# A change to a kernel

A Trainium2 kernel in raw Bass. Each change is traced through the code before it is run; then its result is given, and at the end why.

## The inputs

The reference program's inputs, by name, type and shape:

~~~text
L0_attn_x: float32 [16, 256, 128]
L0_attn_in_proj_w: float32 [512, 128]
L0_attn_conv_w: float32 [256, 1, 4]
L0_attn_conv_b: float32 [256]
L0_attn_x_proj_w: float32 [40, 256]
L0_attn_dt_proj_w: float32 [256, 8]
L0_attn_dt_proj_b: float32 [256]
L0_attn_A_log: float32 [256, 16]
L0_attn_D: float32 [256]
L0_attn_out_proj_w: float32 [128, 256]
L0_attn_ln1_g: float32 [128]
L0_attn_ln1_b: float32 [128]
L0_attn_ln2_g: float32 [128]
L0_attn_ln2_b: float32 [128]
L0_attn_ffn_w1: float32 [512, 128]
L0_attn_ffn_b1: float32 [512]
L0_attn_ffn_w2: float32 [128, 512]
L0_attn_ffn_b2: float32 [128]
L0_ffn_Wg: float32 [8, 128, 512]
L0_ffn_Wu: float32 [8, 128, 512]
L0_ffn_Wd: float32 [8, 512, 128]
~~~

## The kernel

This version passes the check below. Parts that the changes do not touch are left out, as marked.

~~~python
from contextlib import ExitStack
import concourse.bass as bass
from concourse import mybir
F32 = mybir.dt.float32
F32R = mybir.dt.float32r
ALU = mybir.AluOpType
ACT = mybir.ActivationFunctionType
P = 128
EPS = 1e-5
DMA = 16
PACK = {}
_at = 0
# ... lines 13 to 17 left out
def build(nc, x, packed, win, xproj, dtproj, wout, w1, w2, ffn_b2, wg, wu, wd, out):
    B, L, DM = x.shape
    NE, _, FF = wg.shape
    NS = 16
    TOK = 512
    NCH = B * L // TOK
    NJ = TOK // P
    NB = TOK // L
    DI = win.shape[1] // 2
    NT = DI // P
# ... lines 28 to 38 stand in the diff
    DT0 = 2 * BC
    XP = DT0 + DTR
    x_view = x.rearrange("(c b) (h p) d -> c p (b h) d", b=NB, p=P)
    out_view = out.rearrange("(c b) (h p) d -> c p (b h) d", b=NB, p=P)
    with ExitStack() as ctx:
        def sb(name, shape, dt=F32):
            return ctx.enter_context(nc.sbuf_tensor(name, shape, dt))
        def ps(name, shape):
            return ctx.enter_context(nc.psum_tensor(name, shape, F32))
        def sem(name):
            return ctx.enter_context(nc.semaphore(name))
        par = sb("par", [P, PACKED])
        a_neg = sb("a_neg", [P, NT, NS])
        win_sb = sb("win_sb", [P, 2 * DI])
        xproj_sb = sb("xproj_sb", [P, NT, XP])
        dtproj_sb = sb("dtproj_sb", [XP, DI])
        wout_sb = sb("wout_sb", [P, NT, DM])
        w1_sb = sb("w1_sb", [P, FFT * P])
        w2_sb = sb("w2_sb", [P, FFT, DM])
        b2_rows = sb("b2_rows", [P, DM])
        wg_hi = sb("wg_hi", [P, NE, FF], F32R)
        wg_lo = sb("wg_lo", [P, NE, FF], F32R)
# ... lines 61 to 74 stand in the diff
        bcdt = sb("bcdt", [XP, TOK])
# ... lines 76 to 81 stand in the diff
        dA = sb("dA", [P, DA_RING, NT, NB, L])
# ... lines 83 to 101 stand in the diff
        ve = sb("ve", [P, 4, NJ])
        rstd = sb("rstd", [P, 4, NJ])
        ps_g = ps("ps_g", [P, GU_RING, TOK])
        ps_u = ps("ps_u", [P, GU_RING, TOK])
        ps_y = ps("ps_y", [P, TOK])
        ps_b = ps("ps_b", [P, TOK])
        ps_c = ps("ps_c", [P, TOK])
        ps_m = ps("ps_m", [P, TOK])
        def col(name, k=0):
# ... lines 111 to 117 stand in the diff
        ln_var = [sem(f"ln_var{k}") for k in range(4)]
        ln_rstd = [sem(f"ln_rstd{k}") for k in range(4)]
        ln_done = [sem(f"ln_done{k}") for k in range(4)]
        aggr_held = sem("aggr_held")
        m_full, m_free = sem("m_full"), sem("m_free")
        xi_ready = sem("xi_ready")
        conv_taps = sem("conv_taps")
        xc_ready = sem("xc_ready")
        sp_abs = sem("sp_abs")
        sp_exps = sem("sp_exps")
        sp_logs = sem("sp_logs")
# ... lines 129 to 135 stand in the diff
        y_begun = sem("y_begun")
        y2_ready = sem("y2_ready")
        x1_ready = sem("x1_ready")
        x_hi_ready = sem("x_hi_ready")
        gu_full, silu_ready, hm_ready, down_done = (
            sem("gu_full"), sem("silu_ready"), sem("hm_ready"), sem("down_done"))
        yT_ready = sem("yT_ready")
        def wait(eng, s, value):
            if not (isinstance(value, int) and value <= 0):
# ... lines 145 to 155 stand in the diff
            before = sum(has(j, off) for j in range(-1, i) for _, _, off in M_USES)
            names = [n for _, n, off in M_USES if has(i, off)]
            return before + names.index(name) + 1
        ITER = list(range(-1, NCH + 2))
        def pipeline(eng, body):
            for i in ITER:
                if i < LOOP0 or i >= LOOP1:
                    body(i)
                elif i == LOOP0:
# ... lines 165 to 170 stand in the diff
            sp.dma_start(xf[:, :, :], x_view[0, :, :, :]).then_inc(xf_loaded, DMA)
            sp.dma_start(par[:, :], packed).then_inc(par_loaded, DMA)
            sp.dma_start(win_sb[:, :], win).then_inc(small_loaded, DMA)
            sp.dma_start(xproj_sb[:, :, :], xproj.rearrange("(k p) n -> p k n", p=P)).then_inc(small_loaded, DMA)
            sp.dma_start(dtproj_sb[DT0:XP, :], dtproj).then_inc(small_loaded, DMA)
            sp.dma_start(wout_sb[:, :, :], wout.rearrange("(k p) n -> p k n", p=P)).then_inc(small_loaded, DMA)
            sp.dma_start(w1_sb[:, :], w1).then_inc(small_loaded, DMA)
            sp.dma_start(w2_sb[:, :, :], w2.rearrange("(k p) n -> p k n", p=P)).then_inc(small_loaded, DMA)
            sp.dma_start(b2_rows[:, :], ffn_b2).then_inc(small_loaded, DMA)
# ... lines 180 to 193 stand in the diff
                if has(i, -2):
                    sp.wait_ge(m_free, m_count(i, "turn4"))
                    sp.dma_start(out_view[bass.ds(i - 2, 1), :, :, :].rearrange("c p j d -> p (c j) d"), res[:, :, :]).then_inc(stored, DMA)
            for i in ITER:
                if i < LOOP0 or i >= LOOP1 - 1:
                    body(i)
                elif i == LOOP0:
                    with sp.Fori(LOOP0, LOOP1 - 1) as r:
                        body(r)
            sp.wait_ge(stored, DMA * NCH)
        @block.tensor
        def _(pe):
            mm = nc.tensor.matmul
            def m_begin(i, name):
                wait(pe, m_free, m_count(i, name) - 1)
            def turn(dst, src):
# ... lines 210 to 224 stand in the diff
                r = k % GU_RING
                g = c * UNITS + k
                if k == 0:
                    wait(pe, m_free, m_count(c + 1, "turn3"))
                if isinstance(c, int) and c == 0 and f == 0 and e % 2 == 0:
                    pe.wait_ge(stage_lo, N_STAGE)
                wait(pe, hm_ready, g - GU_RING + 1)
                for bank, hi, lo in ((ps_g, wg_hi, wg_lo), (ps_u, wu_hi, wu_lo)):
                    cols = slice(f * P, (f + 1) * P)
                    mm(bank[:, r, :], hi[:, e, cols], x_hi[:, :], start=True, stop=False)
                    mm(bank[:, r, :], hi[:, e, cols], x_lo[:, :], start=False, stop=False)
                    last = mm(bank[:, r, :], lo[:, e, cols], x_hi[:, :], start=False, stop=True)
                last.then_inc(gu_full, 1)
            def down(c, k):
                e, f = divmod(k, FT)
                if k == 0:
                    wait(pe, yT_ready, c)
                    if isinstance(c, int) and c == 0:
                        pe.wait_ge(wd_loaded, DMA)
                    mm(ps_y[:, :], ident_r[:, :], x_hi[:, :], start=True, stop=False)
                    mm(ps_y[:, :], ident_r[:, :], x_lo[:, :], start=False, stop=False)
                wait(pe, hm_ready, c * UNITS + k + 1)
                mm(ps_y[:, :], wd_sb[:, e, f, :], hm[:, k % HM_RING, :], start=False,
                   stop=(k == UNITS - 1)).then_inc(down_done, 1)
            def misc(i, name):
                m_begin(i, name)
                if name in ("z0", "z1"):
                    t = int(name[1])
                    mm(ps_m[:, :], win_sb[:, DI + t * P:DI + (t + 1) * P], xnT[:, :],
                       start=True, stop=True).then_inc(m_full, 1)
                elif name in ("xi0", "xi1"):
                    if name == "xi0":
                        wait(pe, m_free, m_count(i, "turn1"))
                    t = int(name[2])
                    mm(ps_m[:, :], win_sb[:, t * P:(t + 1) * P], xnT[:, :],
                       start=True, stop=True).then_inc(m_full, 1)
                elif name == "turn1":
                    wait(pe, ln_done[0], i + 2)
                    turn(ps_m, xn1[:, :, :].rearrange("p j d -> p (j d)")).then_inc(m_full, 1)
                elif name == "x_proj":
# ... lines 265 to 267 left out
                    last.then_inc(m_full, 1)
                elif name in ("dt0", "dt1"):
                    t = int(name[2])
                    wait(pe, m_free, m_count(i, "x_proj"))
                    mm(ps_m[:, :], dtproj_sb[DT0:XP, t * P:(t + 1) * P], bcdt[DT0:XP, :],
                       start=True, stop=True).then_inc(m_full, 1)
                elif name == "out_proj":
                    wait(pe, y2_ready, i)
                    for j in range(NJ):
                        for t in range(NT):
                            last = mm(ps_m[:, j * P:(j + 1) * P], y2[:, t, j * P:(j + 1) * P], wout_sb[:, t, :],
                                      start=(t == 0), stop=(t == NT - 1))
                    last.then_inc(m_full, 1)
                elif name in ("turn2", "turn3"):
                    k = int(name[4]) - 1
                    wait(pe, ln_done[k], i)
                    turn(ps_m, xn2[:, :, :].rearrange("p j d -> p (j d)")).then_inc(m_full, 1)
                elif name.startswith("ffn1_"):
                    t = int(name[5])
                    wait(pe, m_free, m_count(i, "turn2"))
                    mm(ps_m[:, :], w1_sb[:, t * P:(t + 1) * P], hT[:, :], start=True, stop=True).then_inc(m_full, 1)
                elif name == "ffn2":
                    wait(pe, m_free, m_count(i, "ffn1_3"))
                    for j in range(NJ):
                        for t in range(FFT):
                            last = mm(ps_m[:, j * P:(j + 1) * P], fh[:, t, j * P:(j + 1) * P], w2_sb[:, t, :],
                                      start=(t == 0), stop=(t == FFT - 1))
# ... lines 295 to 316 stand in the diff
        @block.scalar
        def _(act):
            fn = nc.scalar.activation
            def m_wait(i, name):
                act.wait_ge(m_full, m_count(i, name))
            def exps(c, n):
                g = c * NS + n
                wait(act, scanned, g - DA_RING + 1)
                for t in range(NT):
                    last = fn(dA[:, n % DA_RING, t, :, 1:L],
                              dt[:, t, :].rearrange("p (b l) -> p b l", b=NB)[:, :, 1:L],
                              ACT.Exp, scale=a_neg[:, t, n:n + 1])
                last.then_inc(dA_ready, 1)
            def burst(i, q):
                c, n0 = (i, (q + 1) * BURST) if q < 3 else (i + 1, 0)
                if q == 3:
# ... lines 333 to 341 stand in the diff
                g = c * UNITS + k
                act.wait_ge(gu_full, g + 1)
                wait(act, hm_ready, g - SG_RING + 1)
                fn(sg[:, k % SG_RING, :], ps_g[:, k % GU_RING, :], ACT.Silu).then_inc(silu_ready, 1)
            def copy_b(c, n):
                g = c * NS + n
                act.wait_ge(b_spread, g + 1)
                wait(act, w_ready, g - 1)
                fn(b_rep[:, n % 2, :], ps_b[:, :], ACT.Copy).then_inc(b_copied, 1)
            def begin_y(i):
                wait(act, y2_ready, i)
                for t in range(NT):
                    fn(y[:, t, :], xc[:, t, :], ACT.Copy, scale=col("D", t)).then_inc(y_begun, 1)
            def misc(i, name):
                m_wait(i, name)
                if name in ("z0", "z1"):
                    t = int(name[1])
                    wait(act, y2_ready, i)
                    fn(sz[:, t, :], ps_m[:, :], ACT.Silu).then_inc(m_free, 1)
                elif name == "turn1":
                    fn(xnT[:, :], ps_m[:, :], ACT.Identity, scale=col("g1"), bias=col("b1")).then_inc(m_free, 1)
                elif name in ("xi0", "xi1"):
                    t = int(name[2])
                    wait(act, sp_rest, 2 * (i + 1))
                    wait(act, u_ready, i + 1)
                    v = ps_m[:, :].rearrange("p (b l) -> p b l", b=NB)
                    fn(xi[:, t, :, TAPS - 1:], v, ACT.Copy).then_inc(xi_ready, 1)
                    fn(xc[:, t, :].rearrange("p (b l) -> p b l", b=NB), v, ACT.Copy,
                       scale=col("conv_w", TAPS * t + TAPS - 1)).then_inc(m_free, 1)
                elif name == "x_proj":
                    wait(act, bc_lo, i + 1)
                    fn(bcdt[:, :], ps_m[0:XP, :], ACT.Copy).then_inc(m_free, 1)
                elif name in ("dt0", "dt1"):
                    t = int(name[2])
                    if t == 0:
                        wait(act, dt_ready, i + 1)
                        if has(i, -1):
                            wait(act, m_full, m_count(i, "ffn2"))
                    fn(sp_exp[:, t, :], ps_m[:, :], ACT.Abs, bias=col("dt_b", t)).then_inc(sp_abs, 1)
                    fn(sp_relu[:, t, :], ps_m[:, :], ACT.Relu, bias=col("dt_b", t)).then_inc(m_free, 1)
                elif name == "turn2":
                    fn(hT[:, :], ps_m[:, :], ACT.Identity, scale=col("g2"), bias=col("b2")).then_inc(m_free, 1)
                elif name.startswith("ffn1_"):
                    t = int(name[5])
                    if t == 0 and has(i, 0):
                        wait(act, dt_ready, i + 1)
                    fn(fh[:, t, :], ps_m[:, :], ACT.Relu, bias=col("ffn_b1", t)).then_inc(m_free, 1)
# ... lines 389 to 439 stand in the diff
            def ln_stats(k, c, src):
                for j in range(NJ):
                    last = nc.vector.bn_stats(stats[:, k, j, :], src[:, j * P:(j + 1) * P])
                last.then_inc(ln_steps[k], 1)
                dve.wait_ge(ln_steps[k], 2 * c + 1)
                dve.sem_inc(aggr_held, 1)
                for j in range(NJ):
                    last = nc.vector.bn_aggr(mv[:, k, j, :], stats[:, k, j, :])
                last.then_inc(ln_steps[k], 1)
                dve.wait_ge(ln_steps[k], 2 * c + 2)
                ts(ve[:, k, :], mv[:, k, :, 1], EPS, None, ALU.add).then_inc(ln_var[k], 1)
            def ln_norm(k, c, dst, src):
                dve.wait_ge(ln_rstd[k], c + 1)
                for j in range(NJ):
# ... lines 454 to 459 stand in the diff
                g = i * NS + n
                dve.wait_ge(dA_ready, g + 1)
                dve.wait_ge(w_ready, g + 1)
                wait(dve, y_added, g)
# ... lines 464 to 469 stand in the diff
                dve.wait_ge(read_out, g + 1)
                if n == 0:
                    dve.wait_ge(y_begun, 2 * (i + 1))
                tt(y[:, :, :], y[:, :, :], h[:, :, :], ALU.add).then_inc(y_added, 1)
# ... lines 474 to 480 stand in the diff
                tt(flat(x1), flat(xb), ps_m[:, :], ALU.add).then_inc(m_free, 1)
                dve.wait_ge(m_free, m_count(i, "out_proj"))
                ln_stats(1, i - 1, flat(x1))
            def residual2(i):
                tt(flat(x1), flat(x1), flat(xb), ALU.add).then_inc(x1_ready, 1)
                dve.wait_ge(x1_ready, 3 * (i - 1) + 1)
                tt(x1[:, :, :], x1[:, :, :], b2_rows[:, :].unsqueeze(1).to_broadcast([P, NJ, DM]), ALU.add).then_inc(x1_ready, 2)
            def residual3(i):
                dve.wait_ge(x1_ready, 3 * i)
                dve.wait_ge(m_full, m_count(i, "ffn2"))
                tt(flat(x1), flat(x1), ps_m[:, :], ALU.add).then_inc(m_free, 1)
                dve.wait_ge(m_free, m_count(i, "ffn2"))
                ln_stats(2, i - 1, flat(x1))
            def conv(i, t):
                dve.wait_ge(m_free, m_count(i, f"xi{t}"))
                acc = xc[:, t, :].rearrange("p (b l) -> p b l", b=NB)
                for k in range(TAPS - 1):
                    if k:
                        dve.wait_ge(conv_taps, (TAPS - 1) * (2 * (i + 1) + t) + k)
                    stt(acc, xi[:, t, :, k:k + L], col("conv_w", TAPS * t + k), acc,
                        ALU.mult, ALU.add).then_inc(conv_taps, 1)
            def times(c, k):
                g = c * UNITS + k
                dve.wait_ge(silu_ready, g + 1)
                wait(dve, down_done, g - HM_RING + 1)
# ... lines 506 to 512 stand in the diff
            def body(i):
# ... lines 514 to 560 stand in the diff
            ts(a_neg[:, :, :], a_neg[:, :, :], -1.0, None, ALU.mult).then_inc(a_made, 1)
            pipeline(dve, body)
        @block.gpsimd
        def _(pool):
            tt = nc.gpsimd.tensor_tensor
            def rsqrt(k, c):
                pool.wait_ge(ln_var[k], c + 1)
                tt(rstd[:, k, :], ve[:, k, :], minus_half[:, :], ALU.pow).then_inc(ln_rstd[k], 1)
            def dbx(c, n):
                g = c * NS + n
                pool.wait_ge(b_copied, g + 1)
                wait(pool, scanned, g - W_RING + 1)
                if n == 0:
# ... lines 574 to 629 stand in the diff
           L0_ffn_Wg, L0_ffn_Wu, L0_ffn_Wd):
    import numpy as np
    import concourse.bacc as bacc
    from concourse.bass_utils import run_bass_kernel_spmd
    def channels(a, tail=1):
        a = np.asarray(a).reshape(-1, P, tail)
# ... lines 636 to 665 left out
~~~

## The check

Each version is built for the chip and then run in the instruction-level simulator with its race detector on. The run must end, and the outputs must be finite and agree with the reference within bounds. A version can fail by a data race, a semaphore race, a deadlock, NaN or inf, wrong values, a read of memory that it has not written, or a refusal by the build. The simulator fills memory that was never written with NaN and refuses most reads of bytes that still belong to an earlier tile.

## Change 1, to the kernel above

~~~diff
--- before.py
+++ after.py
@@ -28,11 +28,12 @@
     TAPS = 4
     FT = FF // P
     UNITS = NE * FT
-    HALF = UNITS // 2
     FFT = w1.shape[1] // P
     SLOTS = UNITS
-    DA_RING, W_RING, GU_RING, SG_RING, HM_RING = 8, 2, 2, 2, 4
+    SWITCH = 20
+    DA_RING, W_RING, GU_RING, SG_RING, HM_RING = 8, 2, 2, 2, 8
     BURST = 4
+    BURST_AT = (4, 12, 20, 28)
     assert SLOTS == 2 * NS and DM == P and DA_RING == 2 * BURST
     BC = 2 * NS
     DTR = dtproj.shape[0]
@@ -61,14 +62,15 @@
         wu_hi = sb("wu_hi", [P, NE, FF], F32R)
         wu_lo = sb("wu_lo", [P, NE, FF], F32R)
         wd_sb = sb("wd_sb", [P, NE, FT, DM])
-        w_stage = sb("w_stage", [P, 2, FF])
         ident = sb("ident", [P, P])
         ident_r = sb("ident_r", [P, P], F32R)
         pick = sb("pick", [2 * BC, BC])
         pick_r = sb("pick_r", [2 * BC, BC], F32R)
         minus_half = sb("minus_half", [P, NJ])
         xf = sb("xf", [P, NJ, DM])
-        xn1 = sb("xn1", [P, NJ, DM])
+        xn1_hT = sb("xn1_hT", [P, TOK])
+        xn1 = xn1_hT[:, :].rearrange("p (j d) -> p j d", d=DM)
+        hT = xn1_hT
         xnT = sb("xnT", [P, TOK])
         xi = sb("xi", [P, NT, NB, L + TAPS - 1])
         xc = sb("xc", [P, NT, TOK])
@@ -76,6 +78,7 @@
         sp_relu = sb("sp_relu", [P, NT, TOK])
         sz = sb("sz", [P, NT, TOK])
         bc = sb("bc", [2 * BC, TOK], F32R)
+        bc_late = sb("bc_late", [2 * BC, TOK], F32R)
         dt = sb("dt", [P, NT, TOK])
         u = sb("u", [P, NT, TOK])
         b_rep = sb("b_rep", [P, 2, TOK])
@@ -83,19 +86,19 @@
         w = sb("w", [P, W_RING, NT, TOK])
         h = sb("h", [P, NT, TOK])
         y = sb("y", [P, NT, TOK])
-        y2 = sb("y2", [P, NT, TOK])
         xb = sb("xb", [P, NJ, DM])
         x1 = sb("x1", [P, NJ, DM])
         xn2 = sb("xn2", [P, NJ, DM])
-        hT = sb("hT", [P, TOK])
         fh = sb("fh", [P, FFT, TOK])
         sp_exp = fh[:, 0:NT, :]
         sp_log = fh[:, NT:2 * NT, :]
+        y2 = fh[:, 0:NT, :]
         x_hi = sb("x_hi", [P, TOK], F32R)
         x_lo = sb("x_lo", [P, TOK], F32R)
         sg = sb("sg", [P, SG_RING, TOK])
         hm = sb("hm", [P, HM_RING, TOK])
-        yT = sb("yT", [P, TOK])
+        yT = xn2[:, :, :].rearrange("p j d -> p (j d)")
+        w_stage = hm[:, :, :].rearrange("p (r e) f -> p r e f", e=2)
         res = sb("res", [P, NJ, DM])
         stats = sb("stats", [P, 4, NJ, 6])
         mv = sb("mv", [P, 4, NJ, 2])
@@ -111,7 +114,7 @@
             return par[:, PACK[name][0] + k:PACK[name][0] + k + 1]
         par_loaded, small_loaded, wd_loaded = sem("par_loaded"), sem("small_loaded"), sem("wd_loaded")
         stage_loaded, stage_hi, stage_lo = sem("stage_loaded"), sem("stage_hi"), sem("stage_lo")
-        ident_steps, consts_made, a_exp, a_made = sem("ident_steps"), sem("consts_made"), sem("a_exp"), sem("a_made")
+        ident_steps, consts_made, halves_made, a_exp, a_made = sem("ident_steps"), sem("consts_made"), sem("halves_made"), sem("a_exp"), sem("a_made")
         ring_zeroed, pads_zeroed = sem("ring_zeroed"), sem("pads_zeroed")
         xf_loaded, xb_loaded, stored = sem("xf_loaded"), sem("xb_loaded"), sem("stored")
         ln_steps = [sem(f"ln_steps{k}") for k in range(4)]
@@ -129,7 +132,7 @@
         sp_rest = sem("sp_rest")
         sp_round = sem("sp_round")
         dt_ready, u_ready = sem("dt_ready"), sem("u_ready")
-        bc_hi, bc_lo = sem("bc_hi"), sem("bc_lo")
+        bc_hi, bc_lo, bc_kept = sem("bc_hi"), sem("bc_lo"), sem("bc_kept")
         b_spread, c_spread, b_copied = sem("b_spread"), sem("c_spread"), sem("b_copied")
         dA_ready, w_ready = sem("dA_ready"), sem("w_ready")
         scanned, read_out, y_added = sem("scanned"), sem("read_out"), sem("y_added")
@@ -145,11 +148,11 @@
                 eng.wait_ge(s, value)
         def has(i, off):
             return not isinstance(i, int) or 0 <= i + off < NCH
-        M_USES = [(0, "z0", 0), (1, "z1", 0), (2, "out_proj", -1), (3, "turn1", 1), (4, "xi0", 1),
-                  (5, "turn2", -1), (6, "ffn1_0", -1), (7, "ffn1_1", -1), (8, "ffn1_2", -1),
-                  (9, "ffn1_3", -1), (10, "xi1", 1), (11, "ffn2", -1), (13, "x_proj", 1),
-                  (14, "turn3", -1), (16, "dt0", 1), (17, "dt1", 1), (20, "turn4", -2)]
-        LOOP0, LOOP1 = 2, NCH - 1
+        M_USES = [(0, "z0", 0), (1, "z1", 0), (2, "turn1", 1), (3, "out_proj", -1), (4, "xi0", 1),
+                  (7, "xi1", 1), (8, "turn2", -1), (9, "ffn1_0", -1), (10, "ffn1_1", -1), (11, "ffn1_2", -1),
+                  (12, "ffn1_3", -1), (15, "ffn2", -1), (16, "x_proj", 1), (17, "dt0", 1), (18, "dt1", 1),
+                  (19, "turn3", -1), (24, "turn4", -2)]
+        LOOP0, LOOP1 = 2, NCH - 2
         def m_count(i, name):
             if not isinstance(i, int):
                 return m_count(LOOP0, name) + (i - LOOP0) * len(M_USES)
@@ -165,6 +168,15 @@
                     with eng.Fori(LOOP0, LOOP1) as r:
                         body(r)
         N_STAGE = 2 * NE // 2
+        STAGE_RING = HM_RING // 2
+        def stage_piece(i, k):
+            at = {(0, 3 * p + 1): p for p in range(N_STAGE)}
+            return at.get((i, k)) if isinstance(i, int) else None
+        def unit_at(k):
+            return (-2, UNITS - SWITCH + k) if k < SWITCH else (-1, k - SWITCH)
+        def down_slot(j):
+            burst = min(b for b in BURST_AT + (BURST_AT[0] + SLOTS,) if b > j)
+            return burst + 2 if burst - j <= 3 else burst if burst - j <= 5 else j + 6
         block = ctx.enter_context(nc.Block())
         @block.sync
         def _(sp):
@@ -180,14 +192,16 @@
             for s in range(N_STAGE):
                 src = (wg, wu)[s // (NE // 2)]
                 e = 2 * (s % (NE // 2))
-                wait(sp, stage_lo, s)
-                sp.dma_start(w_stage[:, :, :], src[e:e + 2, :, :].rearrange("e p f -> p e f")).then_inc(stage_loaded, DMA)
-                if s == 1:
+                wait(sp, stage_lo, s - STAGE_RING + 1)
+                sp.dma_start(w_stage[:, s % STAGE_RING, :, :], src[e:e + 2, :, :].rearrange("e p f -> p e f")).then_inc(stage_loaded, DMA)
+                if s == STAGE_RING - 1:
                     sp.dma_start(wd_sb[:, :, :, :], wd.rearrange("e (k p) d -> p e k d", p=P)).then_inc(wd_loaded, DMA)
+            sp.wait_ge(ln_done[0], 1)
+            sp.dma_start(xf[:, :, :], x_view[1, :, :, :]).then_inc(xf_loaded, DMA)
             def body(i):
-                if has(i, 2):
-                    wait(sp, ln_done[0], i + 2)
-                    sp.dma_start(xf[:, :, :], x_view[bass.ds(i + 2, 1), :, :, :].rearrange("c p j d -> p (c j) d")).then_inc(xf_loaded, DMA)
+                if has(i, 3):
+                    wait(sp, ln_done[0], i + 3)
+                    sp.dma_start(xf[:, :, :], x_view[bass.ds(i + 3, 1), :, :, :].rearrange("c p j d -> p (c j) d")).then_inc(xf_loaded, DMA)
                 if has(i, -1):
                     wait(sp, x1_ready, 3 * (i - 1))
                     sp.dma_start(xb[:, :, :], x_view[bass.ds(i - 1, 1), :, :, :].rearrange("c p j d -> p (c j) d")).then_inc(xb_loaded, DMA)
@@ -210,15 +224,17 @@
                 for j in range(NJ):
                     last = nc.tensor.transpose(dst[:, j * P:(j + 1) * P], src[:, j * P:(j + 1) * P], ident[:, :])
                 return last
-            def spread(c, n):
-                g = c * NS + n
+            def spread_b(c, n):
                 if n == 0:
                     wait(pe, bc_lo, c + 1)
-                wait(pe, b_copied, g)
+                wait(pe, b_copied, c * NS + n)
                 mm(ps_b[:, :], pick_r[:, n:n + 1].to_broadcast([2 * BC, P]), bc[:, :],
                    start=True, stop=True).then_inc(b_spread, 1)
-                wait(pe, read_out, g)
-                mm(ps_c[:, :], pick_r[:, NS + n:NS + n + 1].to_broadcast([2 * BC, P]), bc[:, :],
+            def spread_c(c, n):
+                if n == 0:
+                    wait(pe, bc_kept, c + 1)
+                wait(pe, read_out, c * NS + n)
+                mm(ps_c[:, :], pick_r[:, NS + n:NS + n + 1].to_broadcast([2 * BC, P]), bc_late[:, :],
                    start=True, stop=True).then_inc(c_spread, 1)
             def up(c, k):
                 e, f = divmod(k, FT)
@@ -295,22 +311,26 @@
                     last.then_inc(m_full, 1)
                 elif name == "turn4":
                     wait(pe, yT_ready, i - 1)
-                    turn(ps_m, yT[:, :]).then_inc(m_full, 1)
+                    turn(ps_m, yT).then_inc(m_full, 1)
             def body(i):
                 for k in range(SLOTS):
-                    uo, uk = (-2, HALF + k) if k < HALF else (-1, k - HALF)
-                    if has(i, uo):
-                        up(i + uo, uk)
-                    if k % 2 == 1 and k < SLOTS - 1 and has(i, 0):
-                        spread(i, (k + 1) // 2)
-                    if k == SLOTS - 1 and has(i, 1):
-                        spread(i + 1, 0)
+                    if k % 2 == 0:
+                        c, n = (0, k // 2 + 1) if k < SLOTS - 2 else (1, 0)
+                        if has(i, c):
+                            spread_b(i + c, n)
+                    elif has(i, 0):
+                        spread_c(i, k // 2)
+                    for j in range(k - SLOTS, k):
+                        if j + SLOTS > 0 and (down_slot(j) if j >= 0 else down_slot(j + SLOTS) - SLOTS) == k:
+                            off, unit = unit_at(j) if j >= 0 else (-2, j + SLOTS - SWITCH)
+                            if has(i, off):
+                                down(i + off, unit)
+                    off, unit = unit_at(k)
+                    if has(i, off):
+                        up(i + off, unit)
                     for slot, name, off in M_USES:
                         if slot == k and has(i, off):
                             misc(i, name)
-                    do, dk = (-2, HALF + k - 2) if k < HALF + 2 else (-1, k - HALF - 2)
-                    if has(i, do):
-                        down(i + do, dk)
             pe.wait_ge(consts_made, 3)
             pe.wait_ge(small_loaded, 7 * DMA)
             pipeline(pe, body)
@@ -333,9 +353,10 @@
                     wait(act, dt_ready, i + 2)
                 for n in range(n0, n0 + BURST):
                     exps(c, n)
-            def softplus_logs(i):
+            def softplus_exp(i):
                 act.wait_ge(sp_abs, 2 * (i + 2))
                 fn(sp_exp, sp_exp, ACT.Exp, scale=-1.0).then_inc(sp_exps, 1)
+            def softplus_log(i):
                 act.wait_ge(sp_exps, i + 2)
                 fn(sp_log, sp_exp, ACT.Ln, bias=1.0).then_inc(sp_logs, 1)
             def silu(c, k):
@@ -389,51 +410,50 @@
                 elif name == "turn3":
                     wait(act, gu_full, UNITS * (i - 1))
                     fn(x_hi[:, :], ps_m[:, :], ACT.Copy).then_inc(x_hi_ready, 1)
+            def split_hi(s):
+                dst = (wg_hi, wu_hi)[s // (NE // 2)]
+                e = 2 * (s % (NE // 2))
+                act.wait_ge(stage_loaded, DMA * (s + 1))
+                fn(dst[:, e:e + 2, :], w_stage[:, s % STAGE_RING, :, :], ACT.Copy).then_inc(stage_hi, 1)
             def conv_silu(i, t):
                 act.wait_ge(conv_taps, (TAPS - 1) * (2 * (i + 1) + t + 1))
                 fn(xc[:, t, :], xc[:, t, :], ACT.Silu, bias=col("conv_b", t)).then_inc(xc_ready, 1)
             def body(i):
                 for k in range(SLOTS):
+                    if k % 2 == 0:
+                        c, n = (0, k // 2 + 1) if k < SLOTS - 2 else (1, 0)
+                        if has(i, c):
+                            copy_b(i + c, n)
                     if k == 1 and has(i, 0):
                         begin_y(i)
-                    q, at = divmod(k, 8)
-                    if at == 3 and has(i, 0 if q < 3 else 1):
-                        burst(i, q)
-                    if k == 19 and has(i, 1):
-                        softplus_logs(i)
-                    if k == HALF + 2 and has(i, -2):
+                    if k in BURST_AT:
+                        q = BURST_AT.index(k)
+                        if has(i, 0 if q < 3 else 1):
+                            burst(i, q)
+                        if q == 2 and has(i, 1):
+                            softplus_exp(i)
+                    if k == 23 and has(i, -2):
                         act.wait_ge(down_done, UNITS * (i - 1))
-                        fn(yT[:, :], ps_y[:, :], ACT.Copy).then_inc(yT_ready, 1)
-                    uo, uk = (-2, HALF + k) if k < HALF else (-1, k - HALF)
-                    if has(i, uo):
-                        silu(i + uo, uk)
-                    if k % 2 == 1 and k < SLOTS - 1 and has(i, 0):
-                        copy_b(i, (k + 1) // 2)
-                    if k == SLOTS - 1 and has(i, 1):
-                        copy_b(i + 1, 0)
+                        fn(yT, ps_y[:, :], ACT.Copy).then_inc(yT_ready, 1)
+                    off, unit = unit_at(k)
+                    if has(i, off):
+                        silu(i + off, unit)
                     for slot, name, off in M_USES:
                         if slot == k and has(i, off) and name not in ("out_proj", "ffn2", "turn4"):
                             misc(i, name)
-                    if k in (5, 12) and has(i, 1):
-                        conv_silu(i, 0 if k == 5 else 1)
+                    if k in (9, 11) and has(i, 1):
+                        conv_silu(i, 0 if k == 9 else 1)
+                    if k == 24 and has(i, 1):
+                        softplus_log(i)
+                    if stage_piece(i, k) is not None:
+                        split_hi(stage_piece(i, k))
             act.wait_ge(par_loaded, DMA)
             lo, hi = PACK["A_log"]
             fn(a_neg[:, :, :].rearrange("p t n -> p (t n)"), par[:, lo:hi], ACT.Exp).then_inc(a_exp, 1)
             act.wait_ge(a_made, 1)
             act.wait_ge(ring_zeroed, 1)
             act.wait_ge(pads_zeroed, 1)
-            body(-1)
-            for s in range(N_STAGE):
-                dst = (wg_hi, wu_hi)[s // (NE // 2)]
-                e = 2 * (s % (NE // 2))
-                act.wait_ge(stage_loaded, DMA * (s + 1))
-                fn(dst[:, e:e + 2, :], w_stage[:, :, :], ACT.Copy).then_inc(stage_hi, 1)
-            for i in ITER[1:]:
-                if i < LOOP0 or i >= LOOP1:
-                    body(i)
-                elif i == LOOP0:
-                    with act.Fori(LOOP0, LOOP1) as r:
-                        body(r)
+            pipeline(act, body)
         @block.vector
         def _(dve):
             tt, ts, stt = nc.vector.tensor_tensor, nc.vector.tensor_scalar, nc.vector.scalar_tensor_tensor
@@ -454,6 +474,8 @@
                     last = ts(dst[:, j, :], src[:, j * P:(j + 1) * P], mv[:, k, j, 0:1], rstd[:, k, j:j + 1],
                               ALU.subtract, ALU.mult)
                 return last
+            def norm1(c):
+                ln_norm(0, c, xn1, flat(xf)).then_inc(ln_done[0], 1)
             def flat(tile):
                 return tile[:, :, :].rearrange("p j d -> p (j d)")
             def scan(i, n):
@@ -464,6 +486,8 @@
                 nc.vector.tensor_tensor_scan(
                     flat(h), dA[:, n % DA_RING, :, :, :].rearrange("p t b l -> p (t b l)"),
                     w[:, n % W_RING, :, :].rearrange("p t l -> p (t l)"), 0.0, ALU.mult, ALU.add).then_inc(scanned, 1)
+            def read(i, n):
+                g = i * NS + n
                 dve.wait_ge(scanned, g + 1)
                 dve.wait_ge(c_spread, g + 1)
                 tt(h[:, :, :], h[:, :, :], ps_c[:, :].unsqueeze(1).to_broadcast([P, NT, TOK]), ALU.mult).then_inc(read_out, 1)
@@ -474,7 +498,9 @@
             def gate(i):
                 dve.wait_ge(y_added, NS * i)
                 dve.wait_ge(m_free, m_count(i - 1, "z1"))
-                tt(y2[:, :, :], y[:, :, :], sz[:, :, :], ALU.mult).then_inc(y2_ready, 1)
+                if has(i, 0):
+                    dve.wait_ge(dt_ready, i + 1)
+                tt(y2, y[:, :, :], sz[:, :, :], ALU.mult).then_inc(y2_ready, 1)
             def residual1(i):
                 dve.wait_ge(xb_loaded, DMA * i)
                 dve.wait_ge(m_full, m_count(i, "out_proj"))
@@ -506,7 +532,8 @@
                 tt(hm[:, k % HM_RING, :], sg[:, k % SG_RING, :], ps_u[:, k % GU_RING, :], ALU.mult).then_inc(hm_ready, 1)
             def split_bc(i):
                 dve.wait_ge(m_free, m_count(i, "x_proj"))
-                wait(dve, c_spread, NS * (i + 1))
+                wait(dve, b_spread, NS * (i + 1))
+                wait(dve, bc_kept, i + 1)
                 nc.vector.tensor_copy(bc[:, :], bcdt[0:2 * BC, :]).then_inc(bc_hi, 1)
                 dve.wait_ge(bc_hi, i + 2)
                 tt(bc[BC:2 * BC, :], bcdt[BC:2 * BC, :], bc[BC:2 * BC, :].bitcast(F32), ALU.subtract).then_inc(bc_lo, 1)
@@ -514,47 +541,51 @@
                 for k in range(SLOTS):
                     if k == 0 and has(i, -1):
                         gate(i)
-                    if k == 1 and has(i, 1):
-                        dve.wait_ge(xf_loaded, DMA * (i + 2))
-                        ln_stats(0, i + 1, flat(xf))
-                    if k == 2 and has(i, 1):
-                        if has(i, 0):
-                            dve.wait_ge(m_full, m_count(i - 1, "turn1"))
-                        ln_norm(0, i + 1, xn1, flat(xf)).then_inc(ln_done[0], 1)
+                    off, unit = unit_at(k)
+                    if has(i, off):
+                        times(i + off, unit)
+                    if k == 19 and has(i, -1):
+                        dve.wait_ge(x_hi_ready, i)
+                        tt(x_lo[:, :], ps_m[:, :], x_hi[:, :].bitcast(F32), ALU.subtract).then_inc(m_free, 1)
+                    if has(i, 0):
+                        (scan if k % 2 == 0 else read)(i, k // 2)
                     if k == 3 and has(i, -1):
                         residual1(i)
-                    if k == 4 and has(i, -1):
+                    if k == 6 and has(i, -1):
                         ln_norm(1, i - 1, xn2, flat(x1)).then_inc(ln_done[1], 1)
-                    if k == 5 and has(i, 1):
+                    if k == 7 and has(i, 1):
                         conv(i, 0)
-                    if k == 7 and has(i, -1):
-                        residual2(i)
-                    if k == 11 and has(i, 1):
+                    if k == 9 and has(i, 1):
                         conv(i, 1)
                     if k == 12 and has(i, -1):
+                        residual2(i)
+                    if k == 15 and has(i, -1):
                         residual3(i)
-                    if k == 13 and has(i, -1):
+                    if k == 17 and has(i, -1):
                         ln_norm(2, i - 1, xn2, flat(x1)).then_inc(ln_done[2], 1)
-                    if k == 15 and has(i, -1):
-                        dve.wait_ge(x_hi_ready, i)
-                        tt(x_lo[:, :], ps_m[:, :], x_hi[:, :].bitcast(F32), ALU.subtract).then_inc(m_free, 1)
-                    if k == 20 and has(i, 1):
+                    if k == 22 and has(i, 1):
                         dve.wait_ge(sp_exps, i + 2)
                         ts(xi[:, :, :, TAPS - 1:], sp_exp.rearrange("p t (b l) -> p t b l", b=NB), 1.0, -1.0,
                            ALU.add, ALU.add).then_inc(sp_round, 1)
-                    if k == 22 and has(i, -2):
+                    if k == 24 and has(i, -2):
                         dve.wait_ge(m_full, m_count(i, "turn4"))
                         ln_stats(3, i - 2, ps_m[:, :])
-                    if k == 23 and has(i, -2):
+                    if k == 26 and has(i, -2):
                         wait(dve, stored, DMA * (i - 2))
                         ln_norm(3, i - 2, res, ps_m[:, :]).then_inc(m_free, 1)
-                    if k == SLOTS - 2 and has(i, 1):
+                    if k == 26 and has(i, 2):
+                        dve.wait_ge(xf_loaded, DMA * (i + 3))
+                        ln_stats(0, i + 2, flat(xf))
+                    if k == 28 and has(i, 1):
                         split_bc(i)
-                    if k % 2 == 0 and has(i, 0):
-                        scan(i, k // 2)
-                    uo, uk = (-2, HALF + k) if k < HALF else (-1, k - HALF)
-                    if has(i, uo):
-                        times(i + uo, uk)
+                    if k == 30 and has(i, 2):
+                        dve.wait_ge(m_full, m_count(i, "turn1"))
+                        if has(i, -1):
+                            dve.wait_ge(m_full, m_count(i, "ffn1_3"))
+                        norm1(i + 2)
+            dve.wait_ge(xf_loaded, DMA)
+            ln_stats(0, 0, flat(xf))
+            norm1(0)
             nc.vector.memset(dA[:, :, :, :, 0:1], 0.0).then_inc(ring_zeroed, 1)
             nc.vector.memset(xi[:, :, :, 0:TAPS - 1], 0.0).then_inc(pads_zeroed, 1)
             dve.wait_ge(a_exp, 1)
@@ -574,56 +605,67 @@
                     pool.wait_ge(u_ready, c + 1)
                 tt(w[:, n % W_RING, :, :], u[:, :, :], b_rep[:, n % 2, :].unsqueeze(1).to_broadcast([P, NT, TOK]),
                    ALU.mult).then_inc(w_ready, 1)
-            def softplus_sum(i):
+            def softplus_sum(i, part):
                 e = sp_exp.rearrange("p t (b l) -> p t b l", b=NB)
-                pool.wait_ge(sp_round, i + 2)
-                pool.wait_ge(sp_logs, i + 2)
-                tt(e, e, xi[:, :, :, TAPS - 1:], ALU.subtract).then_inc(sp_rest, 1)
-                pool.wait_ge(sp_rest, 2 * (i + 1) + 1)
-                tt(sp_log, sp_log, sp_exp, ALU.add).then_inc(sp_rest, 1)
-                pool.wait_ge(sp_rest, 2 * (i + 2))
-                pool.wait_ge(m_free, m_count(i, "dt1"))
-                wait(pool, dA_ready, NS * (i + 1))
-                tt(dt[:, :, :], sp_relu[:, :, :], sp_log, ALU.add).then_inc(dt_ready, 1)
+                if part == 0:
+                    pool.wait_ge(sp_round, i + 2)
+                    tt(e, e, xi[:, :, :, TAPS - 1:], ALU.subtract).then_inc(sp_rest, 1)
+                elif part == 1:
+                    pool.wait_ge(sp_logs, i + 2)
+                    pool.wait_ge(sp_rest, 2 * (i + 1) + 1)
+                    tt(sp_log, sp_log, sp_exp, ALU.add).then_inc(sp_rest, 1)
+                else:
+                    pool.wait_ge(sp_rest, 2 * (i + 2))
+                    pool.wait_ge(m_free, m_count(i, "dt1"))
+                    wait(pool, dA_ready, NS * (i + 1))
+                    tt(dt[:, :, :], sp_relu[:, :, :], sp_log, ALU.add).then_inc(dt_ready, 1)
+            def scale_xc(i):
+                pool.wait_ge(dt_ready, i + 2)
+                wait(pool, w_ready, NS * (i + 1))
+                tt(u[:, :, :], dt[:, :, :], xc[:, :, :], ALU.mult).then_inc(u_ready, 1)
+            def keep_bc(i):
+                pool.wait_ge(bc_lo, i + 2)
+                wait(pool, c_spread, NS * (i + 1))
+                nc.gpsimd.tensor_copy(bc_late[:, :], bc[:, :]).then_inc(bc_kept, 1)
+            def split_lo(s):
+                hi, lo = ((wg_hi, wg_lo), (wu_hi, wu_lo))[s // (NE // 2)]
+                e = 2 * (s % (NE // 2))
+                pool.wait_ge(stage_hi, s + 1)
+                tt(lo[:, e:e + 2, :], w_stage[:, s % STAGE_RING, :, :], hi[:, e:e + 2, :].bitcast(F32),
+                   ALU.subtract).then_inc(stage_lo, 1)
             def body(i):
                 for k in range(SLOTS):
-                    for ln, slot, off in ((0, 1, 1), (1, 3, -1), (2, 12, -1), (3, 22, -2)):
+                    if k % 2 == 0 and k < SLOTS - 2 and has(i, 0):
+                        dbx(i, k // 2 + 1)
+                    if k == SLOTS - 2 and has(i, 1):
+                        dbx(i + 1, 0)
+                    for ln, slot, off in ((1, 4, -1), (2, 16, -1), (3, 25, -2), (0, 28, 2)):
                         if k == slot and has(i, off):
                             rsqrt(ln, i + off)
-                    if k % 2 == 1 and k < SLOTS - 1 and has(i, 0):
-                        dbx(i, (k + 1) // 2)
-                    if k == 20 and has(i, 1):
-                        softplus_sum(i)
+                    if k in (24, 25, 26) and has(i, 1):
+                        softplus_sum(i, k - 24)
+                    if k == SLOTS - 3 and has(i, 1):
+                        scale_xc(i)
                     if k == SLOTS - 1 and has(i, 1):
-                        pool.wait_ge(dt_ready, i + 2)
-                        wait(pool, w_ready, NS * (i + 1))
-                        tt(u[:, :, :], dt[:, :, :], xc[:, :, :], ALU.mult).then_inc(u_ready, 1)
-                        dbx(i + 1, 0)
-            nc.gpsimd.memset(minus_half[:, :], -0.5).then_inc(ident_steps, 1)
+                        keep_bc(i)
+                    if stage_piece(i, k) is not None:
+                        split_lo(stage_piece(i, k))
+            nc.gpsimd.memset(minus_half[:, :], -0.5).then_inc(halves_made, 1)
             nc.gpsimd.memset(ident[:, :], 0.0).then_inc(ident_steps, 1)
             nc.gpsimd.memset(pick[:, :], 0.0).then_inc(ident_steps, 1)
-            pool.wait_ge(ident_steps, 3)
+            pool.wait_ge(ident_steps, 2)
             nc.gpsimd.affine_select(out=ident[:, :], in_=ident[:, :], compare_op=ALU.not_equal, fill=1.0,
                                     base=0, pattern=[[-1, P]], channel_multiplier=1).then_inc(consts_made, 1)
             for part in range(2):
                 nc.gpsimd.affine_select(out=pick[:, :], in_=pick[:, :], compare_op=ALU.not_equal, fill=1.0,
                                         base=-part * BC, pattern=[[-1, BC]], channel_multiplier=1).then_inc(ident_steps, 1)
-                pool.wait_ge(ident_steps, 4 + part)
+                pool.wait_ge(ident_steps, 3 + part)
             pool.wait_ge(consts_made, 1)
+            pool.wait_ge(halves_made, 1)
+            rsqrt(0, 0)
             nc.gpsimd.tensor_copy(ident_r[:, :], ident[:, :]).then_inc(consts_made, 1)
             nc.gpsimd.tensor_copy(pick_r[:, :], pick[:, :]).then_inc(consts_made, 1)
-            body(-1)
-            for s in range(N_STAGE):
-                hi, lo = ((wg_hi, wg_lo), (wu_hi, wu_lo))[s // (NE // 2)]
-                e = 2 * (s % (NE // 2))
-                pool.wait_ge(stage_hi, s + 1)
-                tt(lo[:, e:e + 2, :], w_stage[:, :, :], hi[:, e:e + 2, :].bitcast(F32), ALU.subtract).then_inc(stage_lo, 1)
-            for i in ITER[1:]:
-                if i < LOOP0 or i >= LOOP1:
-                    body(i)
-                elif i == LOOP0:
-                    with pool.Fori(LOOP0, LOOP1) as r:
-                        body(r)
+            pipeline(pool, body)
 def kernel(L0_attn_x, L0_attn_in_proj_w, L0_attn_conv_w, L0_attn_conv_b, L0_attn_x_proj_w, L0_attn_dt_proj_w,
            L0_attn_dt_proj_b, L0_attn_A_log, L0_attn_D, L0_attn_out_proj_w, L0_attn_ln1_g, L0_attn_ln1_b,
            L0_attn_ln2_g, L0_attn_ln2_b, L0_attn_ffn_w1, L0_attn_ffn_b1, L0_attn_ffn_w2, L0_attn_ffn_b2,
~~~

### Trace

1. Hunks in order.
- Constants: `HALF` out; `SWITCH = 20`, `HM_RING` 4 to 8, `BURST_AT` in.
- Buffers: `w_stage` becomes a view of `hm`; `hT` shares bytes with `xn1`; `y2` is `fh[:, 0:NT, :]`, the bytes of `sp_exp`; `yT` is a view of `xn2`; `bc_late` is new.
- Semaphores: `halves_made` and `bc_kept` are new.
- `M_USES` is reordered and `LOOP1 = NCH - 2`. New helpers are `stage_piece`, `unit_at` and `down_slot`.
- sync: the staging ring has `STAGE_RING` places; `xf` of chunk 1 is loaded after the staging loop, later ones from `i + 3`.
- tensor: `spread` is split into `spread_b` and `spread_c`; `down` is placed by `down_slot`.
- scalar: softplus is split into `softplus_exp` and `softplus_log`; `split_hi` moves into the body.
- vector: `scan` and `read` are split; layer norm 0 runs two chunks ahead; `gate` and `split_bc` have new waits.
- gpsimd: `softplus_sum` gets three parts; `scale_xc`, `keep_bc` and `split_lo` are new; the constants use `halves_made`.

2. Shapes and space. `SLOTS == 2 * NS` gives UNITS = 32. `hm` is [128, 8, 512], so `w_stage` is [128, 4, 2, 512]. The DMA puts `src[e:e + 2]` of width FF into it, so FF = 512, FT = 4, NE = 8. N_STAGE is 8 and STAGE_RING is 4. Per partition, `hm` adds 8 KiB and `bc_late` 2 KiB. `w_stage` (4), `hT` (2), `y2` (4, NT = 2 by the 2 * counts) and `yT` (2) give back 12. Use shrinks.

3. Does staging in `hm` collide with `times`? `stage_piece` places pieces at i = 0, k = 1, 4, ..., 22. The first `up` is at i = 1, k = 20, unit 0 of chunk 0. It waits `stage_lo` for 8, and `times` writes `hm` only after `silu_ready` follows that. The bytes are safe. Down unit 0 is at `down_slot(20)` = 26, since 28 - 20 exceeds 5; i = 1 is still an integer, so the `wd_loaded` wait is issued.

4. Constants. `rsqrt(0, 0)` reads `minus_half` after `pool.wait_ge(halves_made, 1)` and `ve` after `ln_var[0]` reaches 1. `ident_steps` counts two memsets, then 3 and 4. `pick_r` is copied after the count 4. The SBUF-only GpSimd copy in `keep_bc` has both operands in SBUF.

5. The start of body(-1). DVE runs `ln_stats(0, 0)` and `norm1(0)`. PE turns at slot 2 after `ln_done[0]` >= 1. ACT writes `xnT`, and xi0 and xi1 follow. DVE convolves at k = 7 and 9, each after its `m_free`. ACT applies `conv_silu` at 9 and 11. x_proj, dt0 and dt1 come at 16 to 18, with every earlier-chunk wait at zero. ACT therefore reaches k = 20 with `sp_abs` = 2, with no dependence on staging.

6. Softplus of chunk 0. At k = 20 ACT runs `fn(sp_exp, sp_exp, ACT.Exp, scale=-1.0).then_inc(sp_exps, 1)`. At k = 24 ACT waits `sp_exps` >= 1 and runs `fn(sp_log, sp_exp, ACT.Ln, bias=1.0).then_inc(sp_logs, 1)`, which reads all of `sp_exp`. At k = 22 DVE waits `sp_exps` >= 1, reads `sp_exp`, writes `xi` and sets `sp_round` to 1. At k = 24 Pool part 0 waits only `pool.wait_ge(sp_round, i + 2)`, that is 1, then issues `tt(e, e, xi[...], ALU.subtract)`, which writes `sp_exp` in place.

7. Does anything order the Ln read before that write? The old function also had `pool.wait_ge(sp_logs, i + 2)` ahead of the subtraction. That wait now stands in part 1, one slot later on Pool and after the write. `sp_round` comes from DVE, which waited only for Exp. No earlier Pool wait in body(-1) concerns ACT's Ln. The slot number 24 on both engines orders nothing, since engines synchronise only through semaphores, as the Trainium skill's "Trainium Architecture — The Big Picture" states. The Ln read and the Pool write of the same bytes are unordered.

8. How close in time are they? Between `sp_exps` and the Pool write lies one DVE op on 1024 elements. Ln starts at the same `sp_exps`, costs about 1 µs, and may need a table load. Overlap is plausible, and Ln could take 1 + (e - round(e)) instead of 1 + e. The missing edge exists in every iteration anyway.

9. Can the pipeline continue past this point? In body(-1), k = 26, `has(-1, 2)` is true and DVE waits `xf_loaded` for 2 * 16 = 32. Only 16 has been posted. The second load stands on SP after the staging loop. For s = 4 SP waits `stage_lo` >= 4 - 4 + 1 = 1. `stage_lo` comes from `split_lo(0)`, in Pool body(0), k = 1. Pool must first pass body(-1), k = 28, where `rsqrt(0, 1)` waits `ln_var[0]` >= 2, posted by the blocked `ln_stats(0, 1)`. SP waits for Pool, Pool for DVE and DVE for SP: a cycle, certain on every schedule.

10. Does the cycle stop the engines before step 6's pair? No. DVE's `sp_round` is at k = 22, before 26. Pool's part 0 is at 24, before 28. ACT's Ln at 24 precedes its first blocked point, `copy_b(0, 0)` at k = 30. Both racing accesses are therefore issued first.

11. Remaining places. `split_bc` overwrites `bc` after `b_spread` and `bc_kept`; `spread_c` reads `bc_late` after `bc_kept`; `keep_bc` waits `c_spread` for 16(i + 1). `gate` writes `y2` over `sp_exp` after `dt_ready` >= i + 1, and that increment follows Pool's use of `sp_exp`. `norm1` waits for the ffn1_3 result before replacing `hT`. These close.

12. Weighing. Two faults stand: the unordered Ln read against Pool's in-place write of `sp_exp`, and the SP, Pool, DVE cycle. Both are certain from the printed waits. The first is met earlier in body(-1), and the race detector is on, so a data race is the expected first report; the hang is the alternative if the detector does not object there.

Verdict before the run: it fails with a data race (chance of passing: 2 in 100).

### Result

The version failed with a data race.

~~~text
RaceCondition: Single-core race (core 0)
WRITE(fh) without proper synchronization with prior op READ(fh) which is Activation instruction #15, but this WRITE is only synchronized with Activation instructions through #14.
Prior Instruction I-2536 : ACT Activation wait:S[sp_exps]>=1 out=[dt.float32@fh_set+1024:[[2048, 128], [1, 1024]]] in=[dt.float32@fh_set:[[2048, 128], [1, 1024]], 1, 1, 0] func=ActivationFunctionType.Ln  update:S[sp_logs]++1
Current Instruction I-5924 :  PL TensorTensor wait:S[sp_round]>=1 out=[dt.float32@fh_set:[[2048, 128], [1, 1024]]] in=[dt.float32@fh_set:[[2048, 128], [1, 1024]], dt.float32@xi_set+3:[[1036, 128], [259, 4], [1, 256]]] op=AluOpType.subtract  update:S[sp_rest]++1
~~~

## Trying a fix

Steps 6 and 7: I-2536 is the Ln, I-5924 part 0's subtraction, ordered only by `sp_round`. The `sp_logs` wait moves there. Step 9's load moves ahead of the staging waits; `xf` must also follow `xb` in SP's body. Overlapping staging loads need one semaphore per place.

~~~diff
--- before.py
+++ after.py
@@ -114,5 +114,6 @@
             return par[:, PACK[name][0] + k:PACK[name][0] + k + 1]
         par_loaded, small_loaded, wd_loaded = sem("par_loaded"), sem("small_loaded"), sem("wd_loaded")
-        stage_loaded, stage_hi, stage_lo = sem("stage_loaded"), sem("stage_hi"), sem("stage_lo")
+        stage_loaded = [sem(f"stage_loaded{r}") for r in range(HM_RING // 2)]
+        stage_hi, stage_lo = sem("stage_hi"), sem("stage_lo")
         ident_steps, consts_made, halves_made, a_exp, a_made = sem("ident_steps"), sem("consts_made"), sem("halves_made"), sem("a_exp"), sem("a_made")
         ring_zeroed, pads_zeroed = sem("ring_zeroed"), sem("pads_zeroed")
@@ -194,13 +195,10 @@
                 e = 2 * (s % (NE // 2))
                 wait(sp, stage_lo, s - STAGE_RING + 1)
-                sp.dma_start(w_stage[:, s % STAGE_RING, :, :], src[e:e + 2, :, :].rearrange("e p f -> p e f")).then_inc(stage_loaded, DMA)
+                sp.dma_start(w_stage[:, s % STAGE_RING, :, :], src[e:e + 2, :, :].rearrange("e p f -> p e f")).then_inc(stage_loaded[s % STAGE_RING], DMA)
                 if s == STAGE_RING - 1:
                     sp.dma_start(wd_sb[:, :, :, :], wd.rearrange("e (k p) d -> p e k d", p=P)).then_inc(wd_loaded, DMA)
-            sp.wait_ge(ln_done[0], 1)
-            sp.dma_start(xf[:, :, :], x_view[1, :, :, :]).then_inc(xf_loaded, DMA)
+                    sp.wait_ge(ln_done[0], 1)
+                    sp.dma_start(xf[:, :, :], x_view[1, :, :, :]).then_inc(xf_loaded, DMA)
             def body(i):
-                if has(i, 3):
-                    wait(sp, ln_done[0], i + 3)
-                    sp.dma_start(xf[:, :, :], x_view[bass.ds(i + 3, 1), :, :, :].rearrange("c p j d -> p (c j) d")).then_inc(xf_loaded, DMA)
                 if has(i, -1):
                     wait(sp, x1_ready, 3 * (i - 1))
@@ -209,4 +207,7 @@
                     sp.wait_ge(m_free, m_count(i, "turn4"))
                     sp.dma_start(out_view[bass.ds(i - 2, 1), :, :, :].rearrange("c p j d -> p (c j) d"), res[:, :, :]).then_inc(stored, DMA)
+                if has(i, 3):
+                    wait(sp, ln_done[0], i + 3)
+                    sp.dma_start(xf[:, :, :], x_view[bass.ds(i + 3, 1), :, :, :].rearrange("c p j d -> p (c j) d")).then_inc(xf_loaded, DMA)
             for i in ITER:
                 if i < LOOP0 or i >= LOOP1 - 1:
@@ -414,5 +415,5 @@
                 dst = (wg_hi, wu_hi)[s // (NE // 2)]
                 e = 2 * (s % (NE // 2))
-                act.wait_ge(stage_loaded, DMA * (s + 1))
+                act.wait_ge(stage_loaded[s % STAGE_RING], DMA * (s // STAGE_RING + 1))
                 fn(dst[:, e:e + 2, :], w_stage[:, s % STAGE_RING, :, :], ACT.Copy).then_inc(stage_hi, 1)
             def conv_silu(i, t):
@@ -610,7 +611,7 @@
                 if part == 0:
                     pool.wait_ge(sp_round, i + 2)
+                    pool.wait_ge(sp_logs, i + 2)
                     tt(e, e, xi[:, :, :, TAPS - 1:], ALU.subtract).then_inc(sp_rest, 1)
                 elif part == 1:
-                    pool.wait_ge(sp_logs, i + 2)
                     pool.wait_ge(sp_rest, 2 * (i + 1) + 1)
                     tt(sp_log, sp_log, sp_exp, ALU.add).then_inc(sp_rest, 1)
~~~

Pool cannot overwrite `sp_exp` before Ln ends. Chunk 1 arrives without `stage_lo`; in body(1), `xb` no longer waits for `ln_done[0]` to reach 4, which DVE posts only at k = 30, after `residual1` has used `xb`. Each staging place counts 16, then 32, with its second load after `stage_lo`. Three more semaphores are used. Another unordered pair among the shared buffers, hidden by the first error, is the main risk. Chance of passing: 77 in 100.

The patched version passed the check.

The run confirms that the four edits together pass; no hunk was tested alone, and the patched version was not run on a chip. The moved `sp_logs` wait cures the race that was reported. It gives up the overlap of Pool's subtraction with Ln. In SP's body the `xf` load now also stands behind the `turn4` wait and the store. The hang in staging, the late `xb` load and the shared `stage_loaded` were never reported by a run, so those cures rest on the code.

## Why change 1 failed

The rule that decides the case comes from the code: an in-place write must be ordered after every reader of the old bytes, and for a reader on another engine that takes a wait that covers it, directly or through other waits. Exp releases two readers of `sp_exp`, and a count posted by one of them says nothing of the other. In the passing kernel both `sp_round` and `sp_logs` stood before the subtraction. A chip would be harmed too: Ln could read the rounding remainder in place of `e` (amount not run).

The trace in hindsight. The forecast was right, and steps 6 and 7 decided it. The result bears out step 10: the pair is reached before the hang.

Step 12 is false in its count of two faults, because the trace passed over two more. SP issues the pieces s = 0 to 3 with no `stage_lo` wait between them, all on the one semaphore `stage_loaded`, and ACT's `split_hi` waits `DMA * (s + 1)`. The skill page on DMA says that increments of a later DMA in flight can fill such a count before the earlier one has landed. The patched version has one semaphore for each place.

The other is a cycle in body(1). SP waits `ln_done[0]` >= 4 for `xf` before it loads `xb`. DVE posts that count at k = 30, but `residual1` waits `xb_loaded` at k = 3. The patched version loads `xb` first.

The cycle of step 9 holds on recount, though the failing run does not show it. The patched version loads `xf` for chunk 1 inside the staging loop, at s = 3, before any wait for `stage_lo`. Step 8's overlap times are an estimate.

To carry over. When a function with several waits is split into parts spread over slots, check for each in-place write that the waits covering every reader of the old bytes still stand before it, not merely before the next use of the result. When a load is moved to run further ahead, check also which later loads of the same queue now stand behind its wait.
